# A change to a kernel

A Trainium2 kernel in raw Bass. Each change is traced through the code before it is run; then its result is given, and at the end why.

## The kernel

This version passes the check below. Parts that the changes do not touch are left out, as marked.

~~~python
from contextlib import ExitStack
import concourse.bass as bass
from concourse import mybir
F32 = mybir.dt.float32
F16 = mybir.dt.float16
BF16 = mybir.dt.bfloat16
I32 = mybir.dt.int32
ACT = mybir.ActivationFunctionType
ALU = mybir.AluOpType
AX = mybir.AxisListType
P = 128
MB = 128
# ... lines 13 to 20 left out
def flamingo_moe_block(nc, x, ctxT, mask, g_xattn, g_ffn, wqT, q_b, wkT, k_b, wvT, v_b, gate_w, w1, w2, out):
    B, L, D = x.shape
    LK = mask.shape[1]
    H, HD = 16, D // 16
    E, _, F = w1.shape
    NT = B * L // P
    TB = L // P
    KD = D // P
    KF = F // P
    HG = P // HD
    NG = H // HG
# ... lines 32 to 37 left out
    TAIL = HK - (NC - 1) * P
    VW = HD + 1
# ... lines 40 to 51 stand in the diff
    TOK = slice(D, D + 1)
    WTS = slice(D + 1, RW)
    NS = 4
    CAP = B * L + MB
    DUMP = (E - 1) * CAP + B * L
    GT = UNROLL
# ... lines 58 to 66 left out
    with ExitStack() as ctx:
        def sb(name, shape, dt):
            return ctx.enter_context(nc.sbuf_tensor(name, shape, dt))
# ... lines 70 to 73 left out
        X = sb("X", [P, NT, D], F32)
# ... lines 75 to 84 left out
        qT = sb("qT", [P, 2, 2, NG, P], F16)
        att = sb("att", [P, D], F32)
        xn2T = sb("xn2T", [P, 2, D], F32)
        wqs = sb("wqs", [P, 2, KD, D], F16)
        lent = {"probT": [probT[:, :], 0],
                "prob": [prob[:, :, :].rearrange("p a b -> p (a b)"), 0]}
        def setup_view(n, where="probT"):
            room, o = lent[where]
            lent[where][1] = o + n
            assert o + n <= room.shape[1]
            return room[:, o:o + n]
# ... lines 96 to 99 left out
        spread = setup_view(LK + P)
        maski = setup_view(B * LK).bitcast(I32).rearrange("p (b k) -> p b k", b=B)
        vb = setup_view(D, "prob")
        wq = setup_view(KD * D, "prob").rearrange("p (k n) -> p k n", k=KD)
        kTf = setup_view(NG * B * LK, "prob").rearrange("p (g n) -> p g n", g=NG)
        kTs = setup_view(NG * B * LK, "prob").bitcast(F16).rearrange("p (s g n) -> p s g n", s=2, g=NG)
# ... lines 106 to 122 stand in the diff
        hidS = setup_view(NS * 512, "spare").bitcast(F16).rearrange("p (q s n) -> p q s n", q=NS, s=2)
        xb = rows[:, 0:4, :].rearrange("p (a h) d -> p a h d", a=2)
        xbT = probT[:, 0:4 * D].bitcast(F16).rearrange("p (a n) -> p a n", a=2)
        yb = rows[:, 4:8, 0:D].rearrange("p (a h) d -> p a h d", a=2)
# ... lines 127 to 130 left out
        before = sb("before", [P, P], BF16)
# ... lines 132 to 137 left out
        qb16 = sb("qb16", [P, NG], F32)
        kb = sb("kb", [P, NG], F32)
        gains = sb("gains", [P, 4], F32)
        gffn = sb("gffn", [P, 1], F32)
        iota_i = rows[:, :, :].rearrange("p a d -> p (a d)")[:, 0:2 * NU].bitcast(I32).rearrange("p (s j) -> p s j", s=2)
# ... lines 143 to 145 left out
        rstd1 = sb("rstd1", [P, NT], F32)
        neghalf = sb("neghalf", [P, NT], F32)
# ... lines 148 to 153 stand in the diff
        mv2 = sb("mv2", [P, 2, 2], F32)
        ve2 = sb("ve2", [P, 2, 1], F32)
# ... lines 156 to 167 left out
        blk_w = sb("blk_w", [P, NU], F32)
        sloti = sb("sloti", [P, 2, 2, GT], I32)
        count = sb("count", [P, E], F32)
        desc = sb("desc", [P, E], F32)
        eoff = sb("eoff", [P, E], F32)
        kstep = sb("kstep", [P, NT], F32)
        jstep = sb("jstep", [P, NU], F32)
# ... lines 175 to 187 stand in the diff
        pT = ps("pT", [P, 512])
        pS = ps("pS", [P, 4, 512])
        pP = ps("pP", [P, 2, 512])
        pO = ps("pO", [P, 512])
        pQ = pT[:, NG * P:2 * NG * P]
# ... lines 193 to 234 left out
        q_ps = sem("q_ps")
        q_hi = sem("q_hi")
        q_lo = sem("q_lo")
# ... lines 238 to 251 left out
        xn2_ready = sem("xn2_ready")
        xbT_hi = sem("xbT_hi")
        held_made = sem("held_made")
# ... lines 255 to 260 left out
        w_lo = sem("w_lo")
        w_lo_v = sem("w_lo_v")
# ... lines 263 to 268 left out
        slots_ready = sem("slots_ready")
# ... lines 270 to 272 left out
        final_done = sem("final_done")
# ... lines 274 to 289 left out
        row_meta = sem("row_meta")
        meta_done = sem("meta_done")
# ... lines 292 to 302 left out
        def by_pool(j):
            return sum(pool_makes(n) for n in range(j + 1))
        def by_vector(j):
            return 2 * (j + 1) - by_pool(j)
        def live(t):
            return not isinstance(t, int) or 0 <= t < NT
# ... lines 309 to 314 left out
        def _(sp):
# ... lines 316 to 323 left out
            for c in range(1, 4):
                sp.dma_start(X[:, c * n:(c + 1) * n, :], xr[:, c * n:(c + 1) * n, :]).then_inc(x_in[c], 16)
# ... lines 326 to 340 left out
            for t in range(NT):
                sp.wait_ge(x1_done, t + 1)
                sp.dma_start(outr[:, t, :], X[:, t, :]).then_inc(x1_sent, 16)
            r = sp.alloc_register("row")
            def load_rows(i):
                if i > 1:
                    sp.wait_ge(xbT_ps, i - 1)
                    sp.wait_ge(meta_done, 3 * (i - 1))
                for h, n in enumerate(units[i]):
                    sp.reg_load(r, blk_r[0:1, n:n + 1])
                    sp.dma_start(xb[:, i % 2, h, :].bitcast(I32), xs[at(sp.snap(r, min_val=0, max_val=DUMP), MB), :]).then_inc(xb_in[i % 2], 16)
# ... lines 352 to 362 stand in the diff
            sp.wait_ge(blk_ready, 3)
            sp.wait_ge(rows_late, 32 * GT)
            for i in range(EP, NJ):
                load_rows(i)
            sp.wait_ge(x1_sent, 16 * NT)
            for a in range(2):
                sp.wait_ge(y_out[a], sent[NJ - 1 if (NJ - 1) % 2 == a else NJ - 2])
        @block.gpsimd
        def _(pool):
            pool.memset(ident[:, :], 0.0).then_inc(const_made, 1)
            pool.memset(ident16[:, :], 0.0).then_inc(const_made, 1)
            pool.memset(neghalf[:, :], -0.5).then_inc(const_made, 1)
# ... lines 375 to 407 left out
            pool.iota(iota_i[:, 0, :], pattern=[[MB, NU]], base=0, channel_multiplier=0).then_inc(chunk_made, 1)
            pool.iota(iota_i[:, 1, :], pattern=[[1, NU]], base=0, channel_multiplier=0).then_inc(chunk_made, 1)
            pool.wait_ge(chunk_made, nsp + 2 * NC + 3)
            pool.tensor_copy(kstep[:, :], iota_i[:, 0, 0:NT]).then_inc(chunk_made, 1)
            pool.tensor_copy(jstep[:, :], iota_i[:, 1, :]).then_inc(chunk_made, 1)
            pool.tensor_scalar(desc[:, :], iota_i[:, 1, 0:E], -1.0, float(E), ALU.mult, ALU.add).then_inc(chunk_made, 1)
            pool.tensor_scalar(eoff[:, :], iota_i[:, 1, 0:E], float(CAP), None, ALU.mult).then_inc(chunk_made, 1)
            pool.tensor_scalar(eoffd[:, :], iota_i[0:1, 1, 0:E], float(CAP), -float(DUMP), ALU.mult, ALU.add).then_inc(chunk_made, 1)
            pool.tensor_copy(estep[:, :], iota_i[0:1, 1, 0:E]).then_inc(chunk_made, 1)
            pool.tensor_copy(rstep[:, :], iota_i[0:1, 0, :]).then_inc(chunk_made, 1)
            pool.iota(tokens[:, :], pattern=[[P, NT]], base=0, channel_multiplier=1).then_inc(tokens_made, 1)
            def inverse_deviation(c):
# ... lines 420 to 423 left out
                pool.tensor_tensor(rstd1[:, q], ve1[:, q], neghalf[:, q], ALU.pow).then_inc(rstd1_done, 1)
                pool.tensor_scalar(nmean1[:, q], mv1[:, q, 0], -1.0, None, ALU.mult).then_inc(nmean1_done, 1)
                pool.wait_ge(rstd1_done, c + 1)
                pool.wait_ge(nmean1_done, c + 1)
                pool.tensor_tensor(shift1[:, q], nmean1[:, q], rstd1[:, q], ALU.mult).then_inc(shift1_done, 1)
# ... lines 429 to 431 left out
            for g in range(NG):
                for h in range(2):
                    pool.tensor_tensor(
                        kbd[:, 1, g, h, :].rearrange("p (j k) -> p j k", j=2),
# ... lines 436 to 443 stand in the diff
                pool.affine_select(out=upto[:, :, :], in_=upto[:, :, :], compare_op=ALU.is_ge, fill=0.0, base=0,
                                   pattern=[[1, E], [-1, E]], channel_multiplier=0).then_inc(zero_made, 1)
                pool.iota(zrows[:, TOK].bitcast(I32), pattern=[[0, 1]], base=B * L, channel_multiplier=1).then_inc(zero_made, 1)
            def stand_in_sent():
# ... lines 448 to 455 stand in the diff
            def deviation(s, u):
                t, a = s - 3, (u + 1) % 2
                if live(t):
                    pool.wait_ge(mv2_done, t + 1)
                    if some(t - 1):
                        pool.wait_ge(xn2_ready, t - 1)
# ... lines 462 to 470 stand in the diff
                    pool.wait_ge(row_meta, grp * 2 + 2)
                    if grp > 0:
# ... lines 473 to 484 stand in the diff
                    scatter(3, grp)
# ... lines 486 to 493 stand in the diff
                    for c in (1, 0)[:pool_makes(j)]:
                        for n in range(0, F, PIECE):
                            ins = pool.tensor_tensor(W[:, j * 2 + c, 1, n:n + PIECE], Wf[:, j * 2 + c + AHEAD, n:n + PIECE],
                                                     W[:, j * 2 + c, 0, n:n + PIECE], ALU.subtract)
                        ins.then_inc(w_lo, 1)
# ... lines 499 to 501 left out
            for i in range(NJ):
# ... lines 503 to 509 stand in the diff
                        in_=yb[:, i % 2, h, :], in_offset=None, compute_op=ALU.add).then_inc(y_out[i % 2], 16)
        @block.scalar
        def _(act):
            act.dma_start(qb[:, :], q_b).then_inc(small_in, 16)
            act.dma_start(kb[:, :], k_b).then_inc(small_in, 16)
            act.dma_start(gains[:, 0:1], g_xattn.rearrange("(o d) -> o d", o=1).broadcast_to([P, 1])).then_inc(gains_in, 16)
            act.dma_start(gains[:, 1:2], g_ffn.rearrange("(o d) -> o d", o=1).broadcast_to([P, 1])).then_inc(gains_in, 16)
            act.dma_start(maski[:, :, :], mask.rearrange("(o b) k -> o b k", o=1).broadcast_to([P, B, LK])).then_inc(mask_in, 16)
            act.dma_start(gate[:, :, :], gate_w.rearrange("(k p) e -> p k e", p=P)).then_inc(gate_in, 16)
            act.wait_ge(gains_in, 32)
            act.activation(gains[:, 2:4], gains[:, 0:2], ACT.Tanh).then_inc(tanh_done, 1)
            act.wait_ge(small_in, 32)
            act.activation(qb16[:, :], qb[:, :], ACT.Copy, scale=QSCALE).then_inc(qb_done, 1)
            act.wait_ge(wq_in, 16)
            act.activation(wqs[:, 0, :, :], wq[:, :, :], ACT.Copy, scale=QSCALE).then_inc(wq_hi, 1)
# ... lines 525 to 528 left out
            act.wait_ge(k_sb, NG)
# ... lines 530 to 538 left out
            def step(s, u, grp):
# ... lines 540 to 573 left out
                if live(j):
                    act.wait_ge(w_in[j % 2], j * 8 + 16 - j % 2 * 8)
                    if j >= AHEAD // 2:
                        act.wait_ge(w_lo, by_pool(j - AHEAD // 2))
                        if by_vector(j - AHEAD // 2) > 0:
                            act.wait_ge(w_lo_v, by_vector(j - AHEAD // 2))
                    weight_high(j, 1)
                    weight_high(j, 0)
                if grp is not None and u == 1:
                    act.wait_ge(gap_ready, grp + 1)
                    act.activation(rv["odds"][:, :], rv["gap"][:, :], ACT.Exp).then_inc(exp_ready, 1)
                t, a = s - 2, u % 2
                if live(t):
                    act.wait_ge(shift_done, t * 2 + 2)
                    act.activation(prob[:, a, :], prob[:, a, :], ACT.Exp,
                                   scale=float(HD) ** -0.5 / QSCALE).then_inc(prob_ready, 1)
                t, a = s, u % 2
                if live(t):
                    act.wait_ge(q_ps, t + 1)
                    if some(t - 1):
                        act.wait_ge(s_ps, t - 1)
                    for g in range(NG):
                        act.activation(qT[:, a, 0, g, :], pQ[:, g * P:(g + 1) * P], ACT.Identity,
                                       bias=qb16[:, g:g + 1]).then_inc(q_hi, 1)
# ... lines 598 to 600 left out
                if live(j) and pool_makes(j):
                    act.wait_ge(w_hi, j * 2 + 2)
                    for c in (1, 0)[:pool_makes(j)]:
                        last = act.activation(Wf[:, j * 2 + c + AHEAD, :], Wf[:, j * 2 + c + AHEAD, :],
# ... lines 605 to 610 stand in the diff
                    if n + 1 > NS:
                        act.wait_ge(h_lo, n + 1 - NS)
                    act.activation(hid[:, n % NS, :], hbank[n % NS][:, 0:512], ACT.Gelu_apprx_tanh,
                                   scale=1.0 / WSCALE).then_inc(h_act, 1)
            def y_copy(i):
                if i == 0:
                    act.wait_ge(rows_late, 32 * GT)
                act.wait_ge(h_used, first_step[i + 1])
# ... lines 619 to 625 stand in the diff
                n = len(units[i]) * D
                act.wait_ge(xbT_ps, i + 1)
# ... lines 628 to 640 left out
        def _(pe):
# ... lines 642 to 666 left out
            def step(s, u, grp):
# ... lines 668 to 755 left out
                if live(t):
                    b = batch_of(pe, t)
                    if isinstance(t, int) and t == 0:
                        pe.wait_ge(kbd_done, B * NG * 2)
                        pe.wait_ge(mask_done, 1)
                    pe.wait_ge(q_lo, NG * (t + 1))
# ... lines 762 to 767 left out
                    for qs, ks in ((0, 0), (0, 1), (1, 0)):
                        for g in range(NG):
                            for r in range(RG):
                                mm = pe.matmul(pS[:, r, g * PW:(g + 1) * PW], qT[r * 32:(r + 1) * 32, a, qs, g, :],
                                               kbd[r * 32:(r + 1) * 32, at(b), g, ks, :].rearrange("p o n -> p (o n)"),
                                               start=False, stop=(qs == 1 and g == NG - 1))
                    mm.then_inc(s_ps, 1)
            attention_steps(pe, step)
# ... lines 776 to 782 stand in the diff
                if i > 1:
                    pe.wait_ge(xbT_sb, i - 1)
                for h in range(len(units[i])):
                    for k in range(KD):
                        mm = pe.transpose(tbank[i % 2][:, k * w + h * P:k * w + (h + 1) * P],
# ... lines 788 to 801 stand in the diff
                    if s + 1 > NS:
                        pe.wait_ge(h_act, s + 1 - NS)
                    for m in range(per):
                        f = (s - first_step[i]) * per + m
                        for n, (k, ws, xp) in enumerate([(k, ws, xp) for k in range(KD)
# ... lines 807 to 810 left out
                    mm.then_inc(h_ps, 1)
# ... lines 812 to 818 stand in the diff
                    pe.wait_ge(h_lo, s + 1)
                    for m in range(per):
                        f = (s - first_step[i]) * per + m
                        for hp, ws in ((0, 0), (1, 0), (0, 1)):
                            for h in range(len(units[i])):
# ... lines 824 to 841 left out
        def _(dve):
# ... lines 843 to 914 left out
            def share_out(g, t0):
                R, V = rt, rv
                base = g * ROUTE
                n = SELECT
                def done(ins):
                    nonlocal n
                    n += 1
                    ins.then_inc(route_done, 1)
                def after():
                    dve.wait_ge(route_done, base + n)
                oh1 = chosen[:, 0, at(t0, GT), :]
                oh2 = chosen[:, 1, at(t0, GT), :]
                dve.wait_ge(exp_ready, g + 1)
                done(dve.tensor_scalar(V["ws"][:, :], V["odds"][:, :], 1.0, None, ALU.add))
                after()
                done(dve.reciprocal(V["rws"][:, :], V["ws"][:, :]))
                after()
                dve.tensor_scalar(comb[:, 0, :], V["rws"][:, :], gffn[:, 0:1], None, ALU.mult).then_inc(first_share, 1)
                done(dve.scalar_tensor_tensor(out=comb[:, 1, :], in0=V["odds"][:, :], scalar=gffn[:, 0:1],
                                              in1=V["rws"][:, :], op0=ALU.mult, op1=ALU.mult))
                assert n == SHARE, n
                dve.wait_ge(first_share, g + 1)
                dve.tensor_tensor(R["w1"][:, :, :], oh1, wide(comb[:, 0, :]), ALU.mult).then_inc(share_done, 1)
                after()
                dve.tensor_tensor(R["w2"][:, :, :], oh2, wide(comb[:, 1, :]), ALU.mult).then_inc(share_done, 1)
            def give_slots(g, t0):
                R = rt
                base = g * ROUTE
                n = SHARE
                oh1 = chosen[:, 0, at(t0, GT), :]
                oh2 = chosen[:, 1, at(t0, GT), :]
                def done(ins):
                    nonlocal n
                    n += 1
                    ins.then_inc(route_done, 1)
                def after():
                    dve.wait_ge(route_done, base + n)
                dve.wait_ge(rank_ps, g + 1)
                dve.wait_ge(s_ps, min(t0 + 2 * UNROLL + 1, NT))
                done(dve.tensor_tensor(R["rank"][:, :, :], pR[:, 0:GT * E].rearrange("p (t e) -> p t e", t=GT),
                                       count[:, :].rearrange("p (o e) -> p o e", o=1).broadcast_to([P, GT, E]), ALU.add))
                after()
                dve.tensor_tensor(count[:, :], pR[:, GT * E:(GT + 1) * E], count[:, :], ALU.add).then_inc(rank_used, 1)
                dve.wait_ge(rank_used, g + 1)
                done(dve.tensor_tensor(R["rank"][:, :, :], R["rank"][:, :, :],
                                       eoff[:, :].rearrange("p (o e) -> p o e", o=1).broadcast_to([P, GT, E]), ALU.add))
                after()
                done(dve.tensor_tensor(R["s1"][:, :, :], R["rank"][:, :, :], oh1, ALU.mult))
                done(dve.tensor_tensor(R["s2"][:, :, :], R["rank"][:, :, :], oh2, ALU.mult))
                after()
                done(dve.tensor_reduce(slot[:, 0, :], R["s1"][:, :, :], AX.X, ALU.add))
                done(dve.tensor_reduce(slot[:, 1, :], R["s2"][:, :, :], AX.X, ALU.add))
                rec = rows[:, g % 2 * GT:(g % 2 + 1) * GT, :]
                dve.wait_ge(share_done, g * 2 + 2)
                dve.wait_ge(tokens_made, 1)
                dve.tensor_copy(rec[:, :, TOK].bitcast(I32), tokens[:, at(t0, GT)].rearrange("p (t o) -> p t o", o=1)).then_inc(row_meta, 1)
                dve.tensor_tensor(rec[:, :, WTS], R["w1"][:, :, :], R["w2"][:, :, :], ALU.add).then_inc(row_meta, 1)
                after()
                dve.tensor_scalar(sloti[:, g % 2, :, :], slot[:, :, :], 0.0, None, ALU.add).then_inc(slots_ready, 1)
                assert n == ROUTE, n
            def block_diagonal_keys():
                dve.wait_ge(kT_lo, 1)
                dve.wait_ge(pair_made, 1)
                for g in range(NG):
                    for h in range(2):
                        dve.tensor_tensor(
                            kbd[:, 0, g, h, :].rearrange("p (j k) -> p j k", j=2),
                            kTs[:, h, g, 0:LK].rearrange("p (o k) -> p o k", o=1).broadcast_to([P, 2, LK]),
                            pairm[:, :, :].broadcast_to([P, 2, LK]), ALU.mult).then_inc(kbd_done, 1)
                dve.wait_ge(mask_in, 16)
                dve.tensor_scalar(maskrow[:, :, 0, :], maski[:, :, :],
                                  0.0, MASKED, ALU.is_gt, ALU.mult).then_inc(mask_done, 1)
# ... lines 987 to 997 left out
            def step(s, u, grp):
                t, a = s - 2, u % 2
                if live(t):
# ... lines 1001 to 1004 left out
                    dve.tensor_reduce(peak, scores, AX.X, ALU.max).then_inc(max_done, 2)
# ... lines 1006 to 1008 left out
                    def shift(r0):
                        dve.tensor_tensor(shifted[:, r0:r0 + 2, :, :], scores[:, r0:r0 + 2, :, :],
                                          peak[:, r0:r0 + 2, :].rearrange("p r (h o) -> p r h o", o=1).broadcast_to([P, 2, HR, LK]),
                                          ALU.subtract).then_inc(shift_done, 1)
                    shift(0)
                t, a = s, u % 2
                if live(t):
                    dve.wait_ge(xnT_hi, t + 1)
                    dve.tensor_tensor(xnT[:, a, 1, :, :], pT[:, 0:KD * P].rearrange("p (k n) -> p k n", k=KD),
                                      xnT[:, a, 0, :, :], ALU.subtract).then_inc(xnT_lo, 1)
# ... lines 1019 to 1022 left out
                if live(t):
                    dve.wait_ge(rstd2_done, t + 1)
                    if t >= 2 * GT:
                        dve.wait_ge(xn2T_ps, t - 2 * GT + 1)
# ... lines 1027 to 1034 stand in the diff
                    heads = pO[:, 0:H * VW].rearrange("p (h w) -> p h w", h=H)
                    dve.reciprocal(rsum[:, a, :], heads[:, :, HD]).then_inc(rsum_done, 1)
                    dve.wait_ge(rsum_done, t + 1)
                    dve.tensor_tensor(att[:, :].rearrange("p (h w) -> p h w", h=H), heads[:, :, 0:HD],
                                      rsum[:, a, :].rearrange("p (h o) -> p h o", o=1).broadcast_to([P, H, HD]),
                                      ALU.mult).then_inc(att_done, 1)
# ... lines 1041 to 1043 left out
                    dve.scalar_tensor_tensor(out=xt, in0=att[:, :], scalar=gains[:, 2:3], in1=xt,
                                             op0=ALU.mult, op1=ALU.add).then_inc(x1_done, 1)
                    n = dve.snap(t + 1)
                    dve.wait_ge(const_made, CONSTS)
                    dve.wait_ge(x1_done, n)
                    dve.bn_stats(stat2[:, a, :], xt).then_inc(stat2_done, 1)
                    n = dve.snap(t + 1)
# ... lines 1051 to 1082 stand in the diff
                return v.rearrange("p (j o) -> p j o", o=1).broadcast_to([v.shape[0], n, E])
            def by_expert(v, n):
                return v.rearrange("p (o e) -> p o e", o=1).broadcast_to([v.shape[0], n, E])
            nearly = 0
            def early_table():
                X = early
# ... lines 1089 to 1094 left out
                dve.wait_ge(w_lo, by_pool(NT - 1))
                dve.wait_ge(w_lo_v, by_vector(NT - 1))
# ... lines 1097 to 1101 left out
                made(dve.tensor_scalar(X["held"][:, :], X["full"][:, :], 2.0, None, ALU.mult))
                made(dve.tensor_tensor(cum[:, 0, :, :], by_expert(X["held"][:, :], E), upto[:, :, :], ALU.mult))
                made(dve.tensor_reduce(X["end"][:, :], cum[:, 0, :, :], AX.X, ALU.add))
                dve.memset(pastP[:, 0:EU, 0:1], 1.0).then_inc(early_made, 1)
                dve.tensor_tensor(X["prev"][:, :], X["end"][:, :], X["held"][:, :], ALU.subtract).then_inc(early_made, 1)
                made(dve.tensor_tensor(pastP[:, 0:EU, 1:], by_unit(jstep[:, 0:EU], EU), by_expert(X["end"][:, :], EU), ALU.is_ge), 3)
                dve.tensor_scalar(X["cap"][:, :], X["prev"][:, :], float(EU), None, ALU.min).then_inc(early_made, 1)
                dve.scalar_tensor_tensor(out=coef[:, 0, :], in0=X["prev"][0:1, :], scalar=-float(MB), in1=eoffd[:, :],
                                         op0=ALU.mult, op1=ALU.add).then_inc(early_made, 1)
                made(dve.tensor_tensor(owner[:, 0:EU, :], pastP[:, 0:EU, 0:E], pastP[:, 0:EU, 1:], ALU.subtract), 3)
                dve.scalar_tensor_tensor(out=X["units"][:, :], in0=X["end"][:, :], scalar=float(EU), in1=X["cap"][:, :],
                                         op0=ALU.min, op1=ALU.subtract).then_inc(early_made, 1)
                made(dve.tensor_tensor(rowP[:, 0:EU, :], by_unit(rstep[:, 0:EU], EU), by_expert(coef[:, 0, :], EU), ALU.add), 2)
                dve.tensor_tensor(named[:, 0:EU, :], owner[0:1, 0:EU, :], by_expert(estep[:, :], EU), ALU.mult).then_inc(early_made, 1)
                made(dve.tensor_tensor(rowP[:, 0:EU, :], rowP[:, 0:EU, :], owner[0:1, 0:EU, :], ALU.mult), 2)
                dve.tensor_reduce(uexp[:, 0:EU], named[:, 0:EU, :], AX.X, ALU.add).then_inc(early_made, 1)
                made(dve.tensor_reduce(urow[:, 0:EU], rowP[:, 0:EU, :], AX.X, ALU.add), 2)
                dve.tensor_scalar(blk_r[:, 0:EU], urow[:, 0:EU], float(DUMP), None, ALU.add).then_inc(early_ready, 1)
                dve.tensor_reduce(blk_e[:, 0:EP], uexp[:, 0:EU].rearrange("p (j o) -> p j o", o=2), AX.X, ALU.max).then_inc(early_ready, 1)
                made(dve.scalar_tensor_tensor(out=eoffx[:, :], in0=X["units"][0:1, :], scalar=float(MB), in1=eoffd[:, :],
                                              op0=ALU.mult, op1=ALU.add))
            attention_steps(dve, step)
            nfin = 1
            def fin(ins, n=1):
                nonlocal nfin
                nfin += n
                ins.then_inc(final_done, 1)
                dve.wait_ge(final_done, nfin)
            def blkdone(ins):
                ins.then_inc(blk_ready, 1)
            def full_table():
                nonlocal nfin
# ... lines 1134 to 1174 stand in the diff
                dve.wait_ge(xbT_hi, i + 1)
                dve.tensor_tensor(xbT[:, i % 2, KD * w:2 * KD * w], tbank[i % 2][:, 0:KD * w], xbT[:, i % 2, 0:KD * w],
# ... lines 1177 to 1185 stand in the diff
                    if s + 1 > NS:
                        dve.wait_ge(h_used, s + 1 - NS)
                    n = s % NS
# ... lines 1189 to 1202 stand in the diff
    from concourse.bass_utils import run_bass_kernel_spmd as run
# ... lines 1204 to 1230 left out
~~~

## The check

Each version is built for the chip and then run in the instruction-level simulator with its race detector on. The run must end, and the outputs must be finite and agree with the reference within bounds. A version can fail by a data race, a semaphore race, a deadlock, NaN or inf, wrong values, a read of memory that it has not written, or a refusal by the build. The simulator fills memory that was never written with NaN and refuses most reads of bytes that still belong to an earlier tile.

## Change 1, to the kernel above

~~~diff
--- before.py
+++ after.py
@@ -40,12 +40,13 @@
     CH = 3
     head0 = [min(P * c // LK, H - CH) for c in range(NC)]
     NP = B * L * 2 // (2 * MB)
-    NU = 2 * NP + E - 1
-    NJ = NP + E - 1
+    NU = 2 * NP + E
+    NJ = NP + E
     EP = 3
     EU = 2 * EP
-    units = [[2 * i, 2 * i + 1] if i < NP else [NP + i] for i in range(NJ)]
-    first_unit = [u[0] for u in units] + [NU]
+    jobs = list(range(NJ))
+    units = [[2 * n, 2 * n + 1] if n < NP else [NP + n] for n in jobs]
+    first_unit = [sum(len(u) for u in units[:i]) for i in range(NJ + 1)]
     first_step = [KF * MB // 512 * u for u in first_unit]
     sent = [MB // P * sum(len(units[n]) for n in range(i % 2, i + 1, 2)) * 16 for i in range(NJ)]
     RW = D + 1 + E
@@ -106,17 +107,16 @@
         spare = Wf[:, WCH:WCH + AHEAD, :].rearrange("p n f -> p (n f)")
         lent["spare"] = [spare, 0]
         over = xn[:, :, :].rearrange("p a d -> p (a d)")[:, NU * E:NU * E + E * NT].rearrange("p (e k) -> p e k", e=E)
-        cum = setup_view(2 * E * E, "spare").rearrange("p (s e k) -> p s e k", s=2, e=E)
-        pastP = setup_view(NU * (E + 1), "spare").rearrange("p (j e) -> p j e", j=NU)
-        pastS = setup_view(E * (E + 1), "spare").rearrange("p (j e) -> p j e", j=E)
-        owner = setup_view(NU * E, "spare").rearrange("p (j e) -> p j e", j=NU)
-        ownerS = setup_view(E * E, "spare").rearrange("p (j e) -> p j e", j=E)
-        rowP = setup_view(NU * E, "spare")[0:1, :].rearrange("p (j e) -> p j e", j=NU)
-        rowS = setup_view(E * E, "spare")[0:1, :].rearrange("p (j e) -> p j e", j=E)
-        named = setup_view(NU * E, "spare")[0:1, :].rearrange("p (j e) -> p j e", j=NU)
-        zrows = setup_view(RW, "spare")
+        cum = setup_view(E * E, "spare").rearrange("p (s e k) -> p s e k", s=1, e=E)
+        NB = 2 * NP
+        pastP = setup_view(NB * (E + 1), "spare").rearrange("p (j e) -> p j e", j=NB)
+        owner = setup_view(NB * E, "spare").rearrange("p (j e) -> p j e", j=NB)
+        rowP = setup_view(NB * E, "spare")[0:1, :].rearrange("p (j e) -> p j e", j=NB)
+        named = setup_view(NB * E, "spare")[0:1, :].rearrange("p (j e) -> p j e", j=NB)
+        lent["wqs"] = [wqs[:, :, :, :].rearrange("p s k n -> p (s k n)").bitcast(F32), 0]
+        zrows = setup_view(RW, "wqs")
         weighed = xn[:, :, :].rearrange("p a d -> p (a d)")[:, 0:NU * E].rearrange("p (j e) -> p j e", j=NU)
-        upto = setup_view(E * E, "spare").rearrange("p (e k) -> p e k", e=E)
+        upto = setup_view(E * E, "wqs").rearrange("p (e k) -> p e k", e=E)
         uexp, urow, srow = (probT[0:1, 4 * D + o:4 * D + o + n]
                             for o, n in ((0, NU), (NU, NU), (2 * NU, E)))
         hid = lent["prob"][0][:, 0:NS * 512].rearrange("p (q n) -> p q n", q=NS)
@@ -148,6 +148,7 @@
         nmean1 = sb("nmean1", [P, NT], F32)
         shift1 = sb("shift1", [P, NT], F32)
         held = sb("held", [P, 1], F32)
+        idle = sb("idle", [P, 1], F32)
         mx = sb("mx", [P, 2, H], F32)
         rsum = sb("rsum", [P, 2, H], F32)
         stat2 = sb("stat2", [P, 2, 6], F32)
@@ -175,13 +176,13 @@
         rstep = sb("rstep", [1, NU], F32)
         nblk = sb("nblk", [P, 2, E], F32)
         held_by = sb("held_by", [P, 2, E], F32)
-        end = sb("end", [P, 2, E], F32)
+        end = sb("end", [P, E], F32)
         estep = sb("estep", [1, E], F32)
         eoffd = sb("eoffd", [1, E], F32)
         eoffx = sb("eoffx", [1, E], F32)
         early = {n: sb("early_" + n, [P, E], F32) for n in ("full", "held", "end", "prev", "cap", "units")}
         coef = sb("coef", [1, 2, E], F32)
-        blk_e = sb("blk_e", [1, NJ], I32)
+        blk_e = sb("blk_e", [1, NP], I32)
         blk_r = sb("blk_r", [1, NU], I32)
         padrow = sb("padrow", [1, E], F32)
         padi = sb("padi", [1, E], I32)
@@ -352,11 +353,14 @@
             sp.wait_ge(early_ready, 1)
             for k in range(GT):
                 sp.wait_ge(rows_sent[k], 32 * (NT // GT - 1))
-            for i in range(EP):
-                load_rows(i)
+            load_rows(0)
+            load_rows(1)
             sp.wait_ge(blk_ready, 1)
             sp.wait_ge(dump_sent, 32)
             for e in range(E):
+                if e == E // 2:
+                    for i in range(2, EP):
+                        load_rows(i)
                 sp.reg_load(r, padi[0:1, e:e + 1])
                 sp.dma_start(xs[at(sp.snap(r, min_val=0, max_val=(E - 1) * CAP + B * L), MB), :], zrows.bitcast(I32)).then_inc(pads_sent, 16)
             sp.wait_ge(pads_sent, 16 * E)
@@ -436,8 +440,7 @@
                         kTs[:, h, g, LK:2 * LK].rearrange("p (o k) -> p o k", o=1).broadcast_to([P, 2, LK]),
                         pairm[:, :, :].broadcast_to([P, 2, LK]), ALU.mult).then_inc(kbd_done, 1)
             def stand_in_rows():
-                pool.wait_ge(w_lo, by_pool(NT - 1))
-                pool.wait_ge(w_lo_v, by_vector(NT - 1))
+                pool.wait_ge(q_ps, NT)
                 pool.memset(zrows, 0.0).then_inc(zero_made, 1)
                 pool.memset(upto[:, :, :], 1.0).then_inc(zero_made, 1)
                 pool.wait_ge(zero_made, 2)
@@ -448,8 +451,8 @@
                 pool.wait_ge(zero_made, 4)
                 pool.dma_start(xs[DUMP:DUMP + MB, :], zrows.bitcast(I32)).then_inc(dump_sent, 16)
                 pool.dma_start(out[B * L:B * L + P, :], zrows[:, 0:D]).then_inc(dump_sent, 16)
-            def scatter(k, g):
-                for c in range(2):
+            def scatter(k, g, ways=(0, 1)):
+                for c in ways:
                     pool.indirect_dma_start(
                         out=xs[:, :], out_offset=bass.IndirectOffsetOnAxis(ap=sloti[:, g % 2, c, k:k + 1], axis=0),
                         in_=rows[:, g % 2 * GT + k, :].bitcast(I32), in_offset=None).then_inc(rows_late if g == NT // GT - 1 else rows_sent[k], 16)
@@ -462,9 +465,25 @@
                     pool.tensor_scalar(ve2[:, a, :], mv2[:, a, 1:2], EPS, None, ALU.add).then_inc(ve2_done, 1)
                     pool.wait_ge(ve2_done, t + 1)
                     pool.tensor_tensor(rstd2[:, a, :], ve2[:, a, :], neghalf[:, 0:1], ALU.pow).then_inc(rstd2_done, 1)
+            def scatter_while_last_tile(s, u, grp):
+                pool.wait_ge(xn2_ready, (grp + 1) * GT)
+                pool.wait_ge(slots_ready, grp + 1)
+                pool.wait_ge(row_meta, grp * 2 + 2)
+                pool.wait_ge(held_made, grp)
+                pool.tensor_tensor(held[:, :], neghalf[:, 0:1], neghalf[:, 0:1], ALU.mult).then_inc(held_made, 1)
+                scatter(0, grp)
+                scatter(1, grp)
+                scatter(2, grp, (0,))
+                deviation(s, u)
+                scatter(2, grp, (1,))
+                scatter(3, grp)
             def step(s, u, grp):
+                if s == NT + 1:
+                    stand_in_rows()
+                    stand_in_sent()
                 if s == NT + 2:
-                    stand_in_rows()
+                    scatter_while_last_tile(s, u, grp)
+                    return
                 if grp is not None and u == 2:
                     pool.wait_ge(xn2_ready, min(s - GT, NT))
                     pool.wait_ge(slots_ready, grp + 1)
@@ -473,12 +492,8 @@
                         pool.wait_ge(held_made, grp)
                     pool.tensor_tensor(held[:, :], neghalf[:, 0:1], neghalf[:, 0:1], ALU.mult).then_inc(held_made, 1)
                     scatter(0, grp)
-                    if s == NT + 2:
-                        deviation(s, u)
                     scatter(1, grp)
-                    if s == NT + 2:
-                        stand_in_sent()
-                if grp is not None and u == 3:
+                if grp is not None and u == 3 and s != NT + 3:
                     pool.wait_ge(xn2_ready, min(s - GT, NT))
                     scatter(2, grp)
                     pool.wait_ge(xn2_ready, min(s - GT + 1, NT))
@@ -486,8 +501,7 @@
                 if s == 1:
                     for c in range(1, 4):
                         inverse_deviation(c)
-                if s != NT + 2:
-                    deviation(s, u)
+                deviation(s, u)
                 j = s - WS
                 if live(j) and pool_makes(j):
                     pool.wait_ge(w_scaled, j + 1)
@@ -503,7 +517,7 @@
                 pool.wait_ge(meta_done, 3 * (i + 1))
                 if i > 0:
                     pool.wait_ge(y_out[(i - 1) % 2], sent[i - 1])
-                for h, n in enumerate(units[i]):
+                for h, n in enumerate(range(first_unit[i], first_unit[i + 1])):
                     pool.wait_ge(y_sb, n + 1)
                     pool.indirect_dma_start(
                         out=out[:, :], out_offset=bass.IndirectOffsetOnAxis(ap=blk_tok[:, n:n + 1], axis=0),
@@ -605,6 +619,7 @@
                                               ACT.Copy, scale=WSCALE)
                     last.then_inc(w_scaled, 1)
             attention_steps(act, step)
+            act.activation(idle[:, :], gains[:, 0:1], ACT.Gelu_apprx_tanh)
             def gelu(i):
                 for n in range(first_step[i], first_step[i + 1]):
                     act.wait_ge(h_ps, n + 1)
@@ -619,7 +634,7 @@
                 act.wait_ge(meta_done, 3 * (i + 1))
                 if i > 1:
                     act.wait_ge(y_out[i % 2], sent[i - 2])
-                for h, n in enumerate(units[i]):
+                for h, n in enumerate(range(first_unit[i], first_unit[i + 1])):
                     act.activation(yb[:, i % 2, h, :], ybank[i % 2][:, h * D:(h + 1) * D], ACT.Copy,
                                    scale=blk_w[:, n:n + 1]).then_inc(y_sb, 1)
             def x_high(i):
@@ -776,7 +791,8 @@
             pe.wait_ge(early_ready, 2)
             pe.wait_ge(w_lo, by_pool(NT - 1))
             pe.wait_ge(w_lo_v, by_vector(NT - 1))
-            ereg = pe.alloc_register("block_expert")
+            ereg = [pe.alloc_register(f"block_expert{a}") for a in range(2)]
+            expert = {}
             def load_x(i):
                 w = len(units[i]) * P
                 pe.wait_ge(xb_in[i % 2], sent[i])
@@ -788,14 +804,17 @@
                                           xb[:, i % 2, h, k * P:(k + 1) * P], ident[:, :])
                 mm.then_inc(xbT_ps, 1)
             def expert_of(i):
-                if i == EP:
+                k = jobs[i]
+                if k >= NP:
+                    return k - NP
+                if k == EP:
                     pe.wait_ge(blk_ready, 3)
-                pe.reg_load(ereg, blk_e[0:1, i:i + 1])
-                return pe.snap(ereg, min_val=0, max_val=E - 1)
+                pe.reg_load(ereg[k % 2], blk_e[0:1, k:k + 1])
+                return pe.snap(ereg[k % 2], min_val=0, max_val=E - 1)
             def up(i):
                 w = len(units[i]) * P
                 per = 512 // w
-                e = expert_of(i)
+                e = expert[i] = expert_of(i)
                 xT = xbT[:, i % 2, 0:2 * KD * w].rearrange("p (s k n) -> p s k n", s=2, k=KD)
                 pe.wait_ge(xbT_sb, i + 1)
                 for s in range(first_step[i], first_step[i + 1]):
@@ -812,7 +831,7 @@
             def down(i):
                 w = len(units[i]) * P
                 per = 512 // w
-                e = expert_of(i)
+                e = expert[i]
                 if i > 1:
                     pe.wait_ge(y_sb, first_unit[i - 1])
                 for s in range(first_step[i], first_step[i + 1]):
@@ -1027,8 +1046,6 @@
                         dve.wait_ge(rows_sent[t % GT], 32 * (t // GT - 1))
                     dve.tensor_scalar(rows[:, r, 0:D], X[:, at(t), :].rearrange("p o d -> p (o d)"), mv2[:, a, 0:1],
                                       rstd2[:, a, :], ALU.subtract, ALU.mult).then_inc(xn2_ready, 1)
-                if s == NT + 3:
-                    early_table()
                 t, a = s - 3, (u + 1) % 2
                 if live(t):
                     dve.wait_ge(o_ps, t + 1)
@@ -1051,32 +1068,37 @@
                     dve.wait_ge(const_made, CONSTS)
                     dve.wait_ge(stat2_done, n)
                     dve.bn_aggr(mv2[:, a, :], stat2[:, a, :]).then_inc(mv2_done, 1)
+                if isinstance(s, int) and s == 0:
+                    block_diagonal_keys()
+                t, a = s, u % 2
+                if live(t):
+                    dve.wait_ge(q_hi, NG * (t + 1))
+                    for g in range(NG):
+                        dve.scalar_tensor_tensor(out=qT[:, a, 1, g, :], in0=pQ[:, g * P:(g + 1) * P],
+                                                 scalar=qb16[:, g:g + 1], in1=qT[:, a, 0, g, :],
+                                                 op0=ALU.add, op1=ALU.subtract).then_inc(q_lo, 1)
                 t = s - 5
                 if live(t):
                     dve.wait_ge(logit_ps, t + 1)
                     dve.tensor_copy(logit[:, t, :], pO[:, LO:LO + E]).then_inc(logit_sb, 1)
+                if s == NT + 3:
+                    early_table()
+                if s == NT + 1:
+                    share_out(grp, grp * GT)
+                    give_slots(grp, grp * GT)
                 j = s - WS
                 if live(j):
                     dve.wait_ge(w_hi, j * 2 + 2)
                     for c in (1, 0)[pool_makes(j):]:
                         dve.scalar_tensor_tensor(out=W[:, j * 2 + c, 1, :], in0=Wf[:, j * 2 + c + AHEAD, :], scalar=WSCALE,
                                                  in1=W[:, j * 2 + c, 0, :], op0=ALU.mult, op1=ALU.subtract).then_inc(w_lo_v, 1)
-                if isinstance(s, int) and s == 0:
-                    block_diagonal_keys()
-                t, a = s, u % 2
-                if live(t):
-                    dve.wait_ge(q_hi, NG * (t + 1))
-                    for g in range(NG):
-                        dve.scalar_tensor_tensor(out=qT[:, a, 1, g, :], in0=pQ[:, g * P:(g + 1) * P],
-                                                 scalar=qb16[:, g:g + 1], in1=qT[:, a, 0, g, :],
-                                                 op0=ALU.add, op1=ALU.subtract).then_inc(q_lo, 1)
                 if isinstance(s, int) and s == 1:
                     block_diagonal_values()
                     for c in range(1, 4):
                         statistics(c)
                 if grp is not None and u == 0:
                     select_experts(grp, grp * GT)
-                if grp is not None and u == 1:
+                if grp is not None and u == 1 and s != NT + 1:
                     share_out(grp, grp * GT)
                     give_slots(grp, grp * GT)
             def by_unit(v, n):
@@ -1134,41 +1156,31 @@
                 fin(dve.tensor_tensor(over[:, :, :], count[:, :].rearrange("p (e o) -> p e o", o=1).broadcast_to([P, E, NT]),
                                       kstep[:, :].rearrange("p (o k) -> p o k", o=1).broadcast_to([P, E, NT]), ALU.is_gt))
                 dve.tensor_tensor(padrow[:, :], count[0:1, :], eoff[0:1, :], ALU.add).then_inc(max_done, 1)
+                dve.tensor_reduce(nblk[:, 1, :], over[:, :, :], AX.X, ALU.add).then_inc(final_done, 1)
+                fin(dve.tensor_reduce(nblk[:, 0, :], over[:, :, :].rearrange("p e (k o) -> p e k o", o=2)[:, :, :, 1], AX.X, ALU.add), 2)
                 dve.wait_ge(max_done, 2 * NT + 1)
                 blkdone(dve.tensor_copy(padi[:, :], padrow[:, :]))
-                fin(dve.tensor_reduce(nblk[:, 1, :], over[:, :, :], AX.X, ALU.add), 1)
-                fin(dve.tensor_reduce(nblk[:, 0, :], over[:, :, :].rearrange("p e (k o) -> p e k o", o=2)[:, :, :, 1], AX.X, ALU.add))
-                dve.scalar_tensor_tensor(out=held_by[:, 0, :], in0=nblk[:, 0, :], scalar=2.0, in1=early["units"][:, :],
-                                         op0=ALU.mult, op1=ALU.subtract).then_inc(final_done, 1)
-                fin(dve.scalar_tensor_tensor(out=held_by[:, 1, :], in0=nblk[:, 0, :], scalar=-2.0, in1=nblk[:, 1, :],
-                                             op0=ALU.mult, op1=ALU.add), 2)
-                fin(dve.tensor_tensor(cum[:, :, :, :], held_by[:, :, :].rearrange("p s (o e) -> p s o e", o=1).broadcast_to([P, 2, E, E]),
-                                      upto[:, :, :].rearrange("p (o e) k -> p o e k", o=1).broadcast_to([P, 2, E, E]), ALU.mult))
-                fin(dve.tensor_reduce(end[:, :, :], cum[:, :, :, :], AX.X, ALU.add))
+                fin(dve.scalar_tensor_tensor(out=held_by[:, 0, :], in0=nblk[:, 0, :], scalar=2.0, in1=early["units"][:, :],
+                                             op0=ALU.mult, op1=ALU.subtract))
+                dve.scalar_tensor_tensor(out=held_by[:, 1, :], in0=nblk[:, 0, :], scalar=-2.0, in1=nblk[:, 1, :],
+                                         op0=ALU.mult, op1=ALU.add).then_inc(final_done, 1)
+                fin(dve.tensor_tensor(cum[:, 0, :, :], by_expert(held_by[:, 0, :], E), upto[:, :, :], ALU.mult), 2)
+                dve.scalar_tensor_tensor(out=coef[:, 1, :], in0=nblk[0:1, 0, :], scalar=2.0 * MB, in1=eoffd[:, :],
+                                         op0=ALU.mult, op1=ALU.add).then_inc(final_done, 1)
+                fin(dve.tensor_reduce(end[:, :], cum[:, 0, :, :], AX.X, ALU.add), 2)
                 dve.memset(pastP[:, EU:, 0:1], 1.0).then_inc(final_done, 1)
-                dve.memset(pastS[:, :, 0:1], 1.0).then_inc(final_done, 1)
-                dve.tensor_tensor(pastP[:, EU:, 1:], by_unit(jstep[:, 0:NU - EU], NU - EU), by_expert(end[:, 0, :], NU - EU), ALU.is_ge).then_inc(final_done, 1)
-                dve.tensor_tensor(pastS[:, :, 1:], by_unit(desc[:, :], E), by_expert(end[:, 1, :], E), ALU.is_gt).then_inc(final_done, 1)
-                fin(dve.scalar_tensor_tensor(out=coef[:, 1, :], in0=held_by[0:1, 0, :], scalar=float(MB), in1=eoffx[:, :],
-                                             op0=ALU.mult, op1=ALU.add), 5)
-                dve.scalar_tensor_tensor(out=coef[:, 0, :], in0=end[0:1, 0, :], scalar=-float(MB), in1=coef[:, 1, :],
+                dve.tensor_tensor(urow[:, NB:], coef[:, 1, :], held_by[0:1, 1, :], ALU.mult).then_inc(final_done, 1)
+                dve.scalar_tensor_tensor(out=coef[:, 0, :], in0=end[0:1, :], scalar=-float(MB), in1=coef[:, 1, :],
                                          op0=ALU.mult, op1=ALU.add).then_inc(final_done, 1)
-                dve.tensor_tensor(owner[:, EU:, :], pastP[:, EU:, 0:E], pastP[:, EU:, 1:], ALU.subtract).then_inc(final_done, 1)
-                fin(dve.tensor_tensor(ownerS[:, :, :], pastS[:, :, 0:E], pastS[:, :, 1:], ALU.subtract), 3)
-                dve.tensor_tensor(rowP[:, EU:, :], by_unit(rstep[:, 0:NU - EU], NU - EU), by_expert(coef[:, 0, :], NU - EU), ALU.add).then_inc(final_done, 1)
-                fin(dve.tensor_tensor(rowS[:, :, :], ownerS[0:1, :, :], by_expert(coef[:, 1, :], E), ALU.mult), 2)
+                fin(dve.tensor_tensor(pastP[:, EU:, 1:], by_unit(jstep[:, 0:NB - EU], NB - EU), by_expert(end[:, :], NB - EU), ALU.is_ge), 4)
+                dve.tensor_tensor(rowP[:, EU:, :], by_unit(rstep[:, 0:NB - EU], NB - EU), by_expert(coef[:, 0, :], NB - EU), ALU.add).then_inc(final_done, 1)
+                fin(dve.tensor_tensor(owner[:, EU:, :], pastP[:, EU:, 0:E], pastP[:, EU:, 1:], ALU.subtract), 2)
                 dve.tensor_tensor(rowP[:, EU:, :], rowP[:, EU:, :], owner[0:1, EU:, :], ALU.mult).then_inc(final_done, 1)
-                fin(dve.tensor_reduce(srow, rowS[:, :, :], AX.X, ALU.add), 2)
-                dve.tensor_tensor(owner[:, NU - E:, :], owner[:, NU - E:, :], ownerS[:, :, :], ALU.add).then_inc(final_done, 1)
-                fin(dve.tensor_reduce(urow[:, EU:], rowP[:, EU:, :], AX.X, ALU.add), 2)
-                dve.tensor_tensor(named[:, EU:, :], owner[0:1, EU:, :], by_expert(estep[:, :], NU - EU), ALU.mult).then_inc(final_done, 1)
-                fin(dve.tensor_tensor(urow[:, NU - E:], urow[:, NU - E:], srow, ALU.add), 2)
+                fin(dve.tensor_tensor(named[:, EU:, :], owner[0:1, EU:, :], by_expert(estep[:, :], NB - EU), ALU.mult), 2)
+                dve.tensor_reduce(urow[:, EU:NB], rowP[:, EU:, :], AX.X, ALU.add).then_inc(final_done, 1)
+                fin(dve.tensor_reduce(uexp[:, EU:NB], named[:, EU:, :], AX.X, ALU.add), 2)
                 blkdone(dve.tensor_scalar(blk_r[:, EU:], urow[:, EU:], float(DUMP), None, ALU.add))
-                fin(dve.tensor_reduce(uexp[:, EU:], named[:, EU:, :], AX.X, ALU.add))
-                dve.tensor_copy(blk_e[:, NP:NJ], uexp[:, 2 * NP:NU]).then_inc(final_done, 1)
-                blkdone(dve.tensor_reduce(blk_e[:, EP:NP], uexp[:, EU:2 * NP].rearrange("p (j o) -> p j o", o=2), AX.X, ALU.max))
-                nfin += 1
-                dve.wait_ge(final_done, nfin)
+                blkdone(dve.tensor_reduce(blk_e[:, EP:NP], uexp[:, EU:NB].rearrange("p (j o) -> p j o", o=2), AX.X, ALU.max))
             def xb_copy(i):
                 c = len(units[i])
                 n, w = first_unit[i], c * P
@@ -1177,9 +1189,14 @@
                                   ALU.subtract).then_inc(xbT_sb, 1)
                 rec = xb[:, i % 2, 0:c, :]
                 dve.tensor_copy(blk_tok[:, n:n + c].rearrange("p (h o) -> p h o", o=1), rec[:, :, TOK].bitcast(I32)).then_inc(meta_done, 1)
-                dve.tensor_tensor(weighed[:, n:n + c, :], rec[:, :, WTS], owner[:, n:n + c, :], ALU.mult).then_inc(meta_done, 1)
-                dve.wait_ge(meta_done, 3 * i + 2)
-                dve.tensor_reduce(blk_w[:, n:n + c], weighed[:, n:n + c, :], AX.X, ALU.add).then_inc(meta_done, 1)
+                if c == 1:
+                    e = D + 1 + jobs[i] - NP
+                    dve.tensor_copy(blk_w[:, n:n + 1], rec[:, 0, e:e + 1]).then_inc(meta_done, 2)
+                else:
+                    b = units[i][0]
+                    dve.tensor_tensor(weighed[:, b:b + c, :], rec[:, :, WTS], owner[:, b:b + c, :], ALU.mult).then_inc(meta_done, 1)
+                    dve.wait_ge(meta_done, 3 * i + 2)
+                    dve.tensor_reduce(blk_w[:, n:n + c], weighed[:, b:b + c, :], AX.X, ALU.add).then_inc(meta_done, 1)
             def split(i):
                 for s in range(first_step[i], first_step[i + 1]):
                     dve.wait_ge(h_act, s + 1)
@@ -1189,14 +1206,13 @@
                     dve.tensor_copy(hidS[:, n, 0, :], hid[:, n, :]).then_inc(h_hi, 1)
                     dve.wait_ge(h_hi, s + 1)
                     dve.tensor_tensor(hidS[:, n, 1, :], hid[:, n, :], hidS[:, n, 0, :], ALU.subtract).then_inc(h_lo, 1)
+            full_table()
             xb_copy(0)
             xb_copy(1)
             for i in range(NJ):
                 if i > 0 and i + 1 < NJ:
                     xb_copy(i + 1)
                 split(i)
-                if i == 0:
-                    full_table()
 def kernel(**inputs):
     import numpy as np
     import concourse.bacc as bacc
~~~

### Trace

1. Hunks in order.
- Sizes: `NU = 2*NP + E`, `NJ = NP + E`, a `jobs` list, and `first_unit` as running sums.
- Views: `cum` loses its second half and the S tables go. `pastP/owner/rowP/named` shrink to `NB = 2*NP`. `zrows` and `upto` move into `wqs`.
- Tensors: `idle` is new, `end` is [P,E], `blk_e` is [1,NP].
- SP: `load_rows(2)` moves into the middle of the pad loop.
- Pool: stand-in rows wait `q_ps` and run at NT+1. Scatters are regrouped at NT+2, and the range form is used in the output loop.
- ACT: one idle Gelu, and ranges in `y_copy`.
- PE: two expert registers, a saved `expert[i]`, and static experts for singles.
- DVE: `q_lo` precedes the logit copy, and `share_out/give_slots` at NT+1 precede the weights. `early_table` comes later in its step. `full_table` is rewritten and runs before `xb_copy(0)`, and `xb_copy` gains a branch for singles.

2. Indices. Take NT = NP = 16, E = 8, D = 256 as an illustration. Job 0 has units [0,1], job 15 has [30,31], job 16 has [32] and job 23 has [39]. `first_unit` is 0,2,...,32,33,...,40, which equals each job's first name. The range loops in Pool and ACT therefore name the same columns as `units`. NU = 40 columns exist in `blk_r` and `blk_w`.

3. Views. Does the loan of `wqs` fit? It holds 2*KD*D = 1024 fp16, which is 512 fp32. `zrows` takes 265 and `upto` 64, so 329, and `setup_view` asserts it. The spare loan shrinks. `over` starts at NU*E = 320 and ends at 448; the width of `xn` is not printed, and the growth is only 8 floats. `idle` is tiny.

4. Who still reads `wqs` when Pool overwrites it? Pool runs `pool.wait_ge(q_ps, NT)` before `pool.memset(zrows, 0.0)`. The q projection of tile NT-1 is the last use that the names suggest; the matmul lines are left out. The w_lo waits protected the spare bytes, which Pool no longer writes here. `early_table` keeps its own `w_lo` and `w_lo_v` waits before writing `cum`. Its wait for `upto` lies among left-out lines; the `zero_made` counts are unchanged and come one step earlier.

5. Pool at NT+2 now returns early. Does that drop a weight job? Skipped is `j = s - WS` with `pool_makes(j)`. The old `stand_in_rows` at the top of NT+2 waited for `w_lo` at `by_pool(NT-1)`, which Pool itself increments. All Pool weight jobs therefore had to be issued by step NT+1, or that version would have hung. Nothing live is skipped.

6. Group at NT+2. `grp` is not the last group: logits have t = s-5, so selection for t0 is at s = t0+8. With NT = 16, s = 18 gives grp 2. The new wait `xn2_ready >= (grp+1)*GT` is 12, exactly the rows 8..11 that are scattered. `slots_ready` 3 and `row_meta` 6 come from DVE's step NT+1. Every k gets both ways: 0, 1, 2 split around `deviation`, and 3. `rows_sent[k]` reaches 96, as SP asks with `32*(NT//GT-1)`. Step NT+3 skips the u==3 scatter, so nothing is sent twice. `held` waits `held_made` 2, then makes 3.

7. Can `deviation(NT+2)` close a circle? It waits `mv2_done` 16 and `xn2_ready` 14. DVE's step NT+2 needs `rstd2_done` 15, made in Pool's step NT+1. Pool's waits before `deviation` need only DVE's step NT+1. No circle.

8. DVE order at NT+1: `share_out` waits `exp_ready` before DVE's own weight work. ACT, before that Exp, may wait `w_lo_v` for job j - AHEAD//2. If ACT's j equals DVE's, that is an earlier step's work. ACT's definition of j is left out, but the old spare sum (near 3990 floats with `hidS`) makes AHEAD larger than 2 for F of 1024, which allows a slip of one job as well. `s_ps` is asked for min(t0+9, NT) = 16, which PE reaches without this step's weights.

9. `q_lo` now precedes the logit copy. A circle needs PE to wait `logit_sb` of this step before its q matmul of this step. q uses pT and logits use pO, so no shared bank demands that. PE's middle lines are left out, and this stays the residual risk.

10. `full_table` counts, from nfin = 1: over 2; two nblk 4; held_by0 5; held_by1 and cum 7; coef1 and end 9; memset, urow tail, coef0, pastP 13; rowP and owner 15; multiply and named 17; two reductions 19. Each n equals the increments since the last fin. The initial one comes from an unprinted line; no removed or moved printed line supplied it. Reads checked: urow tail reads coef1 (by 9) and held_by1 (by 7). Owner reads the memset column (by 13). The rowP multiply reads owner (by 15). blk_e reads uexp (by 19). The Vector page's warning that DRAIN does not protect a same-engine read-after-write is answered by these waits.

11. Values. Unit j after EU: row = 128*j - 128*end + 256*pairs + eoffd, which is 128*(j - prev + early units) + eoffd. For an expert with 5 blocks: pairs 2, held_by1 1, single row 512 + e*CAP. With 4 blocks the product is 0, and adding DUMP gives DUMP, whose rows have zero weights. Pairs total at most NP, since a pair holds more than 128 real rows... that bound alone is too loose.

12. Correcting step 11: can pairs exceed NP? floor(ceil(c/128)/2) is at most (c+127)/256. A pair needs 129 rows for the first, 385 for two. With total 4096 over 8 experts the sum is at most (4096+8*127)/256, so 19 is arithmetically possible, for example several experts with counts just above 385 or 641. The old code's pair table ran up to NU, not 2*NP: its singles filled positions `NU - E:`, starting at 2*NP-1, and its pair formula was identical. Its overflow pair would have no normal pair job, but would fall on the single jobs' positions. The change adds one position but cuts the pair tables to `NB = 2*NP`, so on this point data that passed before passes here if its pairs total at most NP.

13. Singles. `expert_of` returns k - NP, matching urow's tail order. `xb_copy` copies column D+1+e, the expert's own weight; `meta_done` gets 1+2 = 3, as the waits 3*(i+1) ask. Pad rows carry zero there. The SBUF copy is legal.

14. Registers. Pair jobs alternate `ereg[k % 2]`; `down(i)` uses the value snapped in `up(i)`. With up(i+1) before down(i), the other register is loaded. The loop's order is left out. `up(3)` waits `blk_ready` 3, covering `blk_e[EP:NP]`; padi, blk_r and blk_e give exactly three.

15. SP. Job 2's load waits `xbT_ps` 1 and `meta_done` 3. DVE runs `full_table` without any PE or SP wait, then `xb_copy(0)`, so the pads and the load progress. `r` is reloaded for each pad. Early rows lie below count; pads start at count. `dump_sent` is now waited before job 2.

16. The idle Gelu reads `gains[:, 0:1]` after its DMA wait; nobody reads `idle`.

17. Weighing. No certain fault follows. The riskiest new access is Pool's write of `zrows` over `wqs`, closed by `pool.wait_ge(q_ps, NT)`. The left-out PE order around `logit_sb` (a hang) and the pair bound (wrong values) remain as minor doubts. The forecast is a pass.

Verdict before the run: it passes the check (chance of passing: 75 in 100).

### Result

The version failed with a semaphore race.

~~~text
SemaphoreRace: Pool (I-926) increments semaphore 177:rows_sent2 from 64 to 80 and is not ordered after DVE (I-11385)'s wait for it >= 64, which can be met by Pool (I-862) (incremented it to 48), Pool (I-865) (incremented it to 64) and also by Pool (I-865) (incremented it to 64) and this update: on hardware the wait may pass after either.
~~~

## Trying a fix

The wait is DVE's `dve.wait_ge(rows_sent[t % GT], 32 * (t // GT - 1))`: index 2 and value 64 give t = 14. Pool's increments to 48 and 64 are group 1's two scatters; the one from 64 to 80 is group 2's `scatter(2, grp, (0,))`. Two DMA completions are unordered, so the third must follow DVE's wait. The old code waited for `xn2_ready` 15 before `scatter(2, grp)` and 16 before `scatter(3, grp)`; `scatter_while_last_tile` asks only for `(grp + 1) * GT` = 12. `scatter(3, grp)` has the same slip with tile 15. Scatters 0 and 1 are likely covered by `slots_ready` 3, given after tiles 12 and 13 in DVE's step NT+1. Waits inside the function restore both orders and keep the regrouping.

~~~diff
--- before.py
+++ after.py
@@ -474,7 +474,9 @@
                 scatter(0, grp)
                 scatter(1, grp)
+                pool.wait_ge(xn2_ready, NT - 1)
                 scatter(2, grp, (0,))
                 deviation(s, u)
                 scatter(2, grp, (1,))
+                pool.wait_ge(xn2_ready, NT)
                 scatter(3, grp)
             def step(s, u, grp):
~~~

`xn2_ready` 15 and 16 are given by DVE after its `rows_sent` waits for tiles 14 and 15, so both increments become ordered. A deadlock is the new risk. Tile 14 needs `rstd2_done` 15 from Pool's step NT+1, and tile 15 needs 16 from `deviation(s, u)`, issued before the second new wait, so neither closes a circle on the printed lines. A hidden fault in the rewritten table, the moved loads or the left-out PE order remains possible. Chance of passing: 77 in 100.

The patched version passed the check.

The run confirms that the two added waits remove the reported race and that the check then finds no deadlock or other fault; the patched version was not run on a chip. They cure the fault. The third increment did not have to follow DVE's wait: it would also be safe if ordered after the increments to 48 and 64, for example by a Pool wait for `rows_sent[2]` to reach 64 before the scatter is issued. Given up is the chance to issue the first scatter of k = 2 and the scatters of k = 3 before DVE is past tiles 14 and 15. The wait for 12 stays: for k = 0 and 1 the order rests on `slots_ready`, and `NT - 2` there would state it. The line that places tile 13 in DVE's step NT+1 is left out. No run tested either wait alone.

## Why change 1 failed

The rule is in the message and in the Trainium skill's page "DMA: Bandwidth & Descriptors": DMAs in flight that share a semaphore can fill each other's count from separate engines. Before the change the waits for `min(s - GT, NT)` and `min(s - GT + 1, NT)` in the `u == 3` branch protected the scatters of k = 2 and k = 3.

On a chip, part of I-926's count could stand in for an unfinished part of I-865, so DVE could overwrite a row still being read. Not run.

The trace in hindsight. Step 6 went wrong. It accepted "The new wait `xn2_ready >= (grp+1)*GT` is 12, exactly the rows 8..11 that are scattered" and checked that the rows were written and that `rows_sent[k]` ended at 96. It did not ask what else the old, higher waits had ordered.

The body of the branch `if grp is not None and u == 3 and s != NT + 3` still prints both old waits. The diff made the branch skip NT+3 and moved its scatters up without them. Setting DVE's printed `rows_sent` wait beside each scatter that raises the same semaphore would have exposed the race.

Step 7 computed `deviation`'s 14 but asked only about a circle, not whether `scatter(2, grp, (0,))`, issued before `deviation`, is ordered after tile 14's wait. Step 17 therefore ranked the wrong access as riskiest. The `full_table` counts in step 10 recount correctly, and the doubts of steps 9 and 12 did not show in the patched version's run.

To carry over. When DMAs are moved earlier or their preceding waits lowered, check for each shared completion semaphore and each lower-threshold wait that the next increment is ordered after that wait or after the increments that the wait counts, besides checking that the DMA's source is ready.
